# Per-sample channel mixing, ternary two-layer FFN, 4-bit quantisation, residual add

A Trainium2 kernel in Tile, and a series of changes to it. Each change is traced through the code, then its result is given.

Samples go two to a 128-row pair and four pairs to a block, giving sixteen blocks; GpSimd gathers each pair's 64x64 weights into `gather` tiles and `place` copies them into the block-diagonal `diag`, which TensorE multiplies with x. Both FFN weights are ternarised on chip: `mask1` and `signed1` (or `signed2`) build the ternary values, `count1`, `above1` and the sums give alpha, and `widen1` and `widen2` copy 512-column chunks into F32R operands for `layer1` and `layer2`. Block 0 is interleaved with this weight preparation, block 1 and the last three blocks run in `eight`, and blocks 2 to 12 run a seven-product form of the first layer in `seven`. Apart from the instructions of `make_identity`, every engine keeps its own program order through `InOrder`; dependencies between engines, and the reuse of the 20 `big`, 10 `half` and 4 `gather` slots, follow from the order in which the code reads and writes each tile. At the end a global maximum of |y| sets the scale, and each block is rounded through int8, added to x and stored.

## The reference

~~~python
import numpy as np
import jax
import jax.numpy as jnp
def _softmax(x, axis=-1):
    return jax.nn.softmax(x, axis=axis)
def _gelu(x):
    return jax.nn.gelu(x, approximate=True)
def _silu(x):
    return jax.nn.silu(x)
def _sigmoid(x):
    return jax.nn.sigmoid(x)
def _layernorm(x, axis=-1, eps=1e-05):
    m = jnp.mean(x, axis=axis, keepdims=True)
    v = jnp.var(x, axis=axis, keepdims=True)
    return (x - m) / jnp.sqrt(v + eps)
def _scatter_add(tgt, idx, src, axis=0):
    return tgt.at[idx].add(src)
def _segment_sum(src, seg, n):
    return jax.ops.segment_sum(src, seg, n)
kernel_name = 'mk_adaln_ffn_d1_seqx_r4_644fcb'
def setup_inputs(seed: int=0):
    np.random.seed(seed)
    _w = jnp.asarray
    def _rec_inputs():
        import jax
        import jax.numpy as jnp
        _rk = jax.random.key(seed)
        x = -7.109e-05 + 0.9999 * jax.random.normal(jax.random.fold_in(_rk, 1), (128, 64, 512), jnp.float32)
        _lenS = 64 - jax.random.randint(jax.random.fold_in(_rk, 7), (128,), 0, max(1, 64 // 4) + 1, jnp.int32)
        _lenS2 = 64 - jax.random.randint(jax.random.fold_in(_rk, 8), (128,), 0, max(1, 64 // 4) + 1, jnp.int32)
        itok_B_1_198 = jax.random.randint(jax.random.fold_in(_rk, 11), (128,), 1, 199, jnp.int32)
        return (x, itok_B_1_198)
    x, itok_B_1_198 = _rec_inputs()
    def _L0_cond_setup():
        import jax, jax.numpy as jnp
        import numpy as np
        B, C, T = (128, 64, 512)
        S, D = (200, 64)
        key = jax.random.key(seed)
        k1, k2, k3 = jax.random.split(key, 3)
        x = jax.random.normal(k1, (B, C, T), dtype=jnp.float32)
        conditions = jax.random.randint(k2, (B,), 0, S, dtype=jnp.int64)
        weights = jax.random.normal(k3, (S, C, D), dtype=jnp.float32) / jnp.sqrt(jnp.float32(C))
        return {'x': x, 'conditions': conditions, 'weights': weights}
    _L0_cond_all = _L0_cond_setup()
    _L0_cond_in = {k: v for k, v in _L0_cond_all.items() if k in ('weights',)}
    del _L0_cond_all
    def _L0_ffn_setup():
        import jax, jax.numpy as jnp
        import numpy as np
        THRESHOLD = 0.05
        ACT_BITS = 4
        QMAX = 2 ** (ACT_BITS - 1) - 1
        EPS = 1e-08
        def ternarize(W, threshold):
            absW = jnp.abs(W)
            delta = threshold * jnp.max(absW)
            mask = absW > delta
            n = jnp.maximum(jnp.sum(mask), 1)
            alpha = jnp.sum(jnp.where(mask, absW, 0.0)) / n
            Wt = alpha * jnp.sign(W) * mask
            return W + jax.lax.stop_gradient(Wt - W)
        def ternary_linear(x, W, b, threshold=THRESHOLD):
            Wq = ternarize(W, threshold)
            return jnp.einsum('bsd,hd->bsh', x, Wq) + b
        def fp4_activation(x):
            scale = jnp.max(jnp.abs(x)) / QMAX + EPS
            q = jnp.clip(jnp.round(x / scale), -QMAX, QMAX) * scale
            return x + jax.lax.stop_gradient(q - x)
        key = jax.random.key(seed)
        k1, k2, k3, k4, k5 = jax.random.split(key, 5)
        B, S, D, H = (2, 1024, 512, 2048)
        x = jax.random.normal(k1, (B, S, D), dtype=jnp.float32)
        W1 = jax.random.normal(k2, (H, D), dtype=jnp.float32) * (1.0 / np.sqrt(D))
        b1 = jax.random.normal(k3, (H,), dtype=jnp.float32) * 0.02
        W2 = jax.random.normal(k4, (D, H), dtype=jnp.float32) * (1.0 / np.sqrt(H))
        b2 = jax.random.normal(k5, (D,), dtype=jnp.float32) * 0.02
        return {'x': x, 'W1': W1, 'b1': b1, 'W2': W2, 'b2': b2}
    _L0_ffn_all = _L0_ffn_setup()
    _L0_ffn_in = {k: v for k, v in _L0_ffn_all.items() if k in ('W1', 'b1', 'W2', 'b2')}
    del _L0_ffn_all
    return {'x': x, 'itok_B_1_198': itok_B_1_198, 'L0_cond_weights': _L0_cond_in['weights'], 'L0_ffn_W1': _L0_ffn_in['W1'], 'L0_ffn_b1': _L0_ffn_in['b1'], 'L0_ffn_W2': _L0_ffn_in['W2'], 'L0_ffn_b2': _L0_ffn_in['b2']}
def reference(x, itok_B_1_198, L0_cond_weights, L0_ffn_W1, L0_ffn_b1, L0_ffn_W2, L0_ffn_b2):
    import jax
    import jax.numpy as jnp
    def _L0_cond_ref(x, conditions, weights):
        import jax, jax.numpy as jnp
        import numpy as np
        B, C, T = (128, 64, 512)
        S, D = (200, 64)
        w = weights[conditions]
        return jnp.einsum('bct,bcd->bdt', x, w)
    def _L0_ffn_ref(x, W1, b1, W2, b2):
        import jax, jax.numpy as jnp
        import numpy as np
        THRESHOLD = 0.05
        ACT_BITS = 4
        QMAX = 2 ** (ACT_BITS - 1) - 1
        EPS = 1e-08
        def ternarize(W, threshold):
            absW = jnp.abs(W)
            delta = threshold * jnp.max(absW)
            mask = absW > delta
            n = jnp.maximum(jnp.sum(mask), 1)
            alpha = jnp.sum(jnp.where(mask, absW, 0.0)) / n
            Wt = alpha * jnp.sign(W) * mask
            return W + jax.lax.stop_gradient(Wt - W)
        def ternary_linear(x, W, b, threshold=THRESHOLD):
            Wq = ternarize(W, threshold)
            return jnp.einsum('bsd,hd->bsh', x, Wq) + b
        def fp4_activation(x):
            scale = jnp.max(jnp.abs(x)) / QMAX + EPS
            q = jnp.clip(jnp.round(x / scale), -QMAX, QMAX) * scale
            return x + jax.lax.stop_gradient(q - x)
        h = ternary_linear(x, W1, b1)
        h = jax.nn.gelu(h, approximate=False)
        y = ternary_linear(h, W2, b2)
        return fp4_activation(y)
    x = x + _L0_ffn_ref(_L0_cond_ref(x, itok_B_1_198, L0_cond_weights), L0_ffn_W1, L0_ffn_b1, L0_ffn_W2, L0_ffn_b2)
    return x
_drawn_inputs = setup_inputs
def setup_inputs(seed=0):
    import zlib
    import numpy as np
    out = dict(_drawn_inputs(seed))
    spreads = {}
    factors = {}
    for name, (base, spread) in spreads.items():
        noise = np.random.default_rng([zlib.crc32(name.encode()), seed]).standard_normal(out[name].shape)
        drawn = base * np.exp(spread * noise) if base else spread * noise
        out[name] = jnp.asarray(drawn.astype(out[name].dtype))
    for name, factor in factors.items():
        out[name] = (out[name] * factor).astype(out[name].dtype)
    return out
~~~

## The kernel

This version passes the check below.

~~~python
from contextlib import ExitStack
import concourse.bass as bass
import concourse.tile as tile
from concourse import bass_isa, mybir
from concourse._compat import with_exitstack
from concourse.masks import make_identity
F32 = mybir.dt.float32
BF16 = mybir.dt.bfloat16
F32R = mybir.dt.float32r
F8 = mybir.dt.float8e4
I8 = mybir.dt.int8
I32 = mybir.dt.int32
AF = mybir.ActivationFunctionType
ALU = mybir.AluOpType
AX = mybir.AxisListType
PSUM = bass.MemoryType.PSUM
P = 128
THRESHOLD = 0.05
QMAX = 7.0
EPS = 1e-8
class InOrder:
    def __init__(self, tc, engine):
        self._tc, self._engine = tc, engine
    def __getattr__(self, name):
        make = getattr(self._engine, name)
        return lambda *args, **kw: self._tc.keep_in_program_order(make(*args, **kw))
@with_exitstack
def tile_cond_ternary_ffn(
    ctx: ExitStack,
    tc: tile.TileContext,
    x: bass.AP,
    conditions: bass.AP,
    weights: bass.AP,
    W1: bass.AP,
    b1: bass.AP,
    W2: bass.AP,
    b2: bass.AP,
    out: bass.AP,
):
    nc = tc.nc
    pe, act, dve, pool, sp = (
        InOrder(tc, e) for e in (nc.tensor, nc.scalar, nc.vector, nc.gpsimd, nc.sync)
    )
    B, C, T = x.shape
    S, _, D = weights.shape
    NT = T // P
    NH = W1.shape[1]
    assert 2 * C == P and 2 * D == P and C == D and W1.shape == (P, NH, NT, P)
    PAIRS = 4
    BLK = PAIRS * P
    NB = B // (2 * PAIRS)
    NG = 4
    GH = NH // NG
    WCH = GH * T
    LAG = 2
    SEVEN = range(2, 13)
    HALF = BLK // 2
    const = ctx.enter_context(tc.tile_pool(name="const", bufs=1))
    big = ctx.enter_context(tc.tile_pool(name="big", bufs=20))
    gather = ctx.enter_context(tc.tile_pool(name="gather", bufs=PAIRS))
    half = ctx.enter_context(tc.tile_pool(name="half", bufs=10))
    ps_c = ctx.enter_context(tc.tile_pool(name="ps_c", bufs=2, space=PSUM))
    ps_h = ctx.enter_context(tc.tile_pool(name="ps_h", bufs=2, space=PSUM))
    ps_y = ctx.enter_context(tc.tile_pool(name="ps_y", bufs=1, space=PSUM))
    x_blk = x.rearrange("(n j p) c t -> n (p c) j t", j=PAIRS, p=2)
    out_blk = out.rearrange("(n j p) c t -> n (p c) j t", j=PAIRS, p=2)
    def pair_of_pairs(h):
        return slice(h * PAIRS // 2, (h + 1) * PAIRS // 2)
    def load_x(n):
        xt = big.tile([P, PAIRS, T], F32, tag="big", name=f"xt_{n}")
        for h in range(2):
            js = pair_of_pairs(h)
            sp.dma_start(out=xt[:, js, :], in_=x_blk[n][:, js, :])
        return [xt[:, pair_of_pairs(h), :] for h in range(2)]
    def half_x(n, h):
        xt = half.tile([P, PAIRS // 2, T], F32, tag="half", name=f"xt_{n}_{h}")
        sp.dma_start(out=xt, in_=x_blk[n][:, pair_of_pairs(h), :])
        return xt
    def split_x(n):
        return [half_x(n, h) for h in range(2)]
    first = big.tile([P, 4, P], F32, tag="big", name="first")
    cond_i, cond_f, wrap = (first[:, i, : B // 2] for i in range(3))
    cond_i = cond_i.bitcast(I32)
    act.dma_start(out=cond_i, in_=conditions)
    nat1, nat2 = [], []
    PIECES = [[slice(0, GH)], [slice(0, GH)], [slice(0, 2), slice(2, GH)]]
    PIECES.append([slice(0, 2), slice(2, 3), slice(3, GH)])
    W1f = W1.rearrange("p k c h -> p k (c h)")
    for g in range(NG):
        w = big.tile([P, GH, T], F32, tag="big", name=f"nat1_{g}")
        for ks in PIECES[g]:
            sp.dma_start(out=w[:, ks, :], in_=W1f[:, g * GH :, :][:, ks, :])
        nat1.append(w)
    x_next = load_x(0)
    b1t = const.tile([P, NH], F32)
    sp.dma_start(out=b1t, in_=b1)
    for g in range(NG):
        w = big.tile([P, GH, T], F32, tag="big", name=f"nat2_{g}")
        sp.dma_start(out=w, in_=W2[:, g * GH : (g + 1) * GH, :])
        nat2.append(w)
    b2b = const.tile([P, T], F32)
    sp.dma_start(out=b2b, in_=b2.partition_broadcast(P))
    ones_b = const.tile([P, P], BF16)
    pool.memset(ones_b, 1.0)
    ident_f = const.tile([P, P], F32)
    make_identity(nc, ident_f)
    ones_f = const.tile([P, P], F32)
    pool.memset(ones_f, 1.0)
    unused = const.tile([P, 1], F32)
    act.activation(unused, ones_f[:, :1], AF.Gelu)
    chan = const.tile([P, 1], I32)
    for h in range(2):
        pool.iota(chan[h * C : (h + 1) * C, :], pattern=[[0, 1]], base=0, channel_multiplier=1)
    chan_f = const.tile([P, 1], F32)
    dve.tensor_copy(chan_f, chan)
    rows = const.tile([P, B // 2], I32)
    dve.tensor_copy(cond_f, cond_i)
    dve.tensor_scalar(wrap, cond_f, 0.0, float(S), ALU.is_lt, ALU.mult)
    dve.tensor_tensor(cond_f, cond_f, wrap, ALU.add)
    dve.tensor_scalar(cond_f, cond_f, 0.0, float(S - 1), ALU.max, ALU.min)
    dve.tensor_scalar(rows, cond_f, float(C), chan_f, ALU.mult, ALU.add)
    def half_of(h):
        return slice(h * C, (h + 1) * C)
    table = weights.rearrange("s c d -> (s c) d")
    diag = const.tile([P, PAIRS, P], F32)
    pool.memset(diag, 0.0)
    def fetch(n, j):
        pair = n * PAIRS + j
        wg = gather.tile([P, D], F32, tag="wg", name=f"wg_{pair}")
        pool.indirect_dma_start(
            out=wg[:, :],
            out_offset=None,
            in_=table,
            in_offset=bass.IndirectOffsetOnAxis(ap=rows[:, pair : pair + 1], axis=0),
        )
        return wg
    def place(j, wg):
        for h in range(2):
            pool.tensor_copy(diag[half_of(h), j, h * D : (h + 1) * D], wg[half_of(h), :])
    def parts(n):
        return [big.tile([P, NT, BLK], F32R, tag="big", name=f"x{k}_{n}") for k in range(2)]
    def split(src, hi, lo, engine=dve):
        act.copy(hi, src)
        engine.tensor_tensor(lo, src, hi, ALU.subtract)
    def pair_of(xt, j):
        return xt[j // 2][:, j % 2, :]
    def mix(xp, j, pc):
        for c in range(NT):
            pe.matmul(
                out=pc[:, c, :],
                lhsT=xp[:, c * P : (c + 1) * P],
                rhs=diag[:, j, :],
                start=True,
                stop=True,
            )
    def condition(n, j, xp, two):
        pc = ps_c.tile([P, NT, P], F32, tag="pc", name=f"pc_{n}_{j}")
        mix(xp, j, pc)
        split(pc, *(t[:, :, j * P : (j + 1) * P] for t in two))
    def spread(top1, out, wide_top):
        dve.tensor_copy(wide_top, top1.to_broadcast([P, P]))
        tops = ps_c.tile([P, P], F32, tag="pc", name=f"tops_{out.name}")
        pe.transpose(tops, wide_top, ident_f)
        return tops
    def thresholds(w, top, room):
        top1 = const.tile([P, 1], F32, name=f"top1_{w}")
        dve.tensor_reduce(top1, top, AX.X, ALU.max)
        delta = const.tile([P, 1], F32, name=f"delta_{w}")
        tops = spread(top1, delta, room)
        yield
        dve.tensor_reduce(delta, tops, AX.X, ALU.max)
        dve.tensor_scalar(delta, delta, THRESHOLD, None, ALU.mult)
        minus = const.tile([P, 1], F32, name=f"minus_{w}")
        dve.tensor_scalar(minus, delta, -1.0, None, ALU.mult)
        yield delta, minus
    def alpha_of(w, sums, count):
        dve.tensor_scalar(count, count, 1.0, None, ALU.max)
        dve.reciprocal(count, count)
        alpha = const.tile([P, 1], F32, name=f"alpha_{w}")
        dve.tensor_tensor(alpha, sums, count, ALU.mult)
        return alpha
    def flat(w):
        return w.rearrange("p a b -> p (a b)")
    signs = [big.tile([P, 2, WCH], BF16, tag="big", name=f"signs_{i}") for i in range(2)]
    masks = [big.tile([P, 2, WCH], BF16, tag="big", name=f"masks_{i}") for i in range(2)]
    terns = [big.tile([P, 2, WCH], BF16, tag="big", name=f"terns_{i}") for i in range(2)]
    junk = big.tile([P, 2, WCH], BF16, tag="big", name="junk")
    above, above_last = junk[:, 0, :], junk[:, 1, :]
    top_1 = const.tile([P, sum(map(len, PIECES))], F32)
    sums1 = const.tile([P, NG], F32)
    def group1(tiles, g):
        return tiles[g // 2][:, g % 2, :]
    def sign1(g):
        act.activation(group1(signs, g), flat(nat1[g]), AF.Sign)
    def abs1(g):
        if g == NG - 1:
            mags.append(big.tile([P, GH, T], F32, tag="big", name="mag"))
        else:
            mags.append(nat1[g])
        act.activation(flat(mags[g]), flat(nat1[g]), AF.Abs)
    mags = []
    idle = ps_h.tile([P, T], F32, tag="ph", name="idle")
    pool.memset(above[:, :T], 1.0)
    for _ in range(54):
        pe.matmul(out=idle, lhsT=ones_b, rhs=above[:, :T], start=True, stop=True)
    at = 0
    for g in range(NG):
        for ks in PIECES[g]:
            dve.tensor_reduce(
                top_1[:, at : at + 1],
                flat(nat1[g][:, ks, :]),
                AX.X,
                ALU.max,
                apply_absolute_value=True,
            )
            at += 1
        if g < NG - 1:
            sign1(g)
            abs1(g)
    fetched = [fetch(0, j) for j in range(PAIRS)]
    for j in range(PAIRS):
        place(j, fetched[j])
    two_next = parts(0)
    pcs = []
    def mix0(j):
        pc = ps_y.tile([P, NT, P], F32, tag=f"py{j}", name=f"pc_0_{j}")
        mix(pair_of(x_next, j), j, pc)
        pcs.append(pc)
    def hi0(j):
        act.copy(two_next[0][:, :, j * P : (j + 1) * P], pcs[j])
    def lo0(j):
        part = slice(j * P, (j + 1) * P)
        dve.tensor_tensor(
            two_next[1][:, :, part], pcs[j], two_next[0][:, :, part], ALU.subtract
        )
    find = thresholds("w1", top_1, first[:, 3, :P])
    next(find)
    delta1, minus1 = next(find)
    for j in range(PAIRS):
        mix0(j)
    hi0(0)
    hi0(1)
    def mask1(g, part=slice(0, WCH)):
        dve.tensor_scalar(
            group1(masks, g)[:, part], flat(mags[g])[:, part], delta1, None, ALU.is_gt
        )
    def signed1(g, part=slice(0, WCH)):
        dve.tensor_tensor(
            group1(terns, g)[:, part],
            group1(masks, g)[:, part],
            group1(signs, g)[:, part],
            ALU.mult,
        )
    def count1(g, number, first, final):
        for i in range(WCH // T):
            pe.matmul(
                out=number,
                lhsT=ones_b,
                rhs=group1(masks, g)[:, i * T : (i + 1) * T],
                start=(first and i == 0),
                stop=(final and i == WCH // T - 1),
            )
    def above1(g):
        act.activation(
            above, flat(mags[g]), AF.Relu, bias=minus1, accum_out=sums1[:, g : g + 1]
        )
    parts1 = slice(0, WCH // 2), slice(WCH // 2, WCH)
    wf1 = [half.tile([P, 2, NT, P], F32R, tag="half", name=f"wf1_{i}") for i in range(2)]
    w1f = [wf1[i // 2][:, i % 2] for i in range(4)]
    cond = {0: two_next}
    hidden = {}
    wide1 = {}
    wide2 = {}
    ypsum = {}
    ys = []
    ymax = const.tile([P, NB + 1, PAIRS], F32)
    alpha = {}
    def widen1(n, hc):
        if n == 0:
            w = w1f[hc % 4]
            g, i = divmod(hc, GH)
            pool.tensor_copy(flat(w), group1(terns, g)[:, i * T : (i + 1) * T])
        else:
            w = w1f[hc % 2]
            pool.tensor_copy(flat(w), w1t[:, hc])
        wide1[n, hc] = w
    def widen2(n, hc):
        if n == 0 and hc < NH - LAG:
            w = w2f[hc % 4]
        elif n == NB - 1 and hc == NH - 1:
            w = flat(w1f[0])
        else:
            w = w2f[hc % 2]
        if n == 0 and hc < NH - LAG:
            g, i = divmod(hc, GH)
            pool.tensor_copy(w, group1(terns2, g)[:, i * T : (i + 1) * T])
        else:
            pool.tensor_copy(w, w2t[:, hc])
        wide2[n, hc] = w
    def layer1(n, hc, ph, pieces=1, between=None):
        w = wide1.pop((n, hc))
        for i in range(pieces):
            part = slice(i * BLK // pieces, (i + 1) * BLK // pieces)
            for c in range(NT):
                if between is not None and c == NT // 2:
                    between()
                for k in range(2):
                    pe.matmul(
                        out=ph[:, part],
                        lhsT=w[:, c, :],
                        rhs=cond[n][k][:, c, part],
                        start=(c == 0 and k == 0),
                        stop=(c == NT - 1 and k == 1),
                    )
    def bend(n, hc, ph, two, hf, engine=dve):
        act.activation(hf, ph, AF.Gelu, bias=b1t[:, hc : hc + 1], scale=alpha[1])
        if engine is None:
            act.copy(two[0], hf)
            open_low[n, hc] = lambda: dve.tensor_tensor(two[1], hf, two[0], ALU.subtract)
        else:
            split(hf, *two, engine)
        hidden[n, hc] = two
    open_low = {}
    def low(n, hc):
        open_low.pop((n, hc), lambda: None)()
    def layer2(n, hc, js=range(PAIRS)):
        two = hidden[n, hc]
        w = wide2[n, hc]
        if n not in ypsum:
            ypsum[n] = [
                ps_y.tile([P, T], F32, tag=f"py{j}", name=f"py{j}_{n}") for j in range(PAIRS)
            ]
        for j in js:
            for k in range(2):
                pe.matmul(
                    out=ypsum[n][j],
                    lhsT=two[k][:, j * P : (j + 1) * P],
                    rhs=w,
                    start=(hc == 0 and k == 0),
                    stop=(hc == NH - 1 and k == 1),
                )
    def result(n, j):
        if j == 0:
            ys.append(big.tile([P, PAIRS, T], F32, tag="big", name=f"y{n}"))
        dve.scalar_tensor_tensor(
            ys[n][:, j, :], ypsum[n][j], alpha[2], b2b, ALU.mult, ALU.add
        )
    def largest(n, j):
        dve.tensor_reduce(
            ymax[:, n, j : j + 1], ys[n][:, j, :], AX.X, ALU.max, apply_absolute_value=True
        )
    waiting = {}
    pairs0 = {}
    rings = [half.tile([P, 2, BLK], F32, tag="half", name=f"ring_{i}") for i in range(6)]
    ring = [t[:, i, :] for t in rings for i in range(2)]
    def early(hc, between=None):
        slot = (hc + 1) % 5
        if slot < 2:
            ph = ps_h.tile([P, BLK], F32, tag="ph", name=f"ph_0_{hc}")
        else:
            ph = ps_y.tile([P, BLK], F32, tag=f"py{slot - 2}", name=f"ph_0_{hc}")
        layer1(0, hc, ph, 2 if hc == 0 else 1, between)
        waiting[hc] = ph
    def early_bend(hc):
        if hc % 2 == 0:
            pairs0[hc // 2] = big.tile([P, 2, 2, BLK], F32R, tag="big", name=f"h_{hc}")
        two = [pairs0[hc // 2][:, hc % 2, k, :] for k in range(2)]
        on_pool = hc % 2 == 0 and hc < NH - 2
        bend(0, hc, waiting.pop(hc), two, ring[hc % len(ring)], pool if on_pool else None)
    def alpha_1():
        count = const.tile([P, 1], F32, name="count1")
        dve.tensor_reduce(count, number, AX.X, ALU.add)
        yield
        total = ps_c.tile([P, NG], F32, tag="pc", name="total1")
        pe.matmul(out=total, lhsT=ones_f, rhs=sums1, start=True, stop=True)
        count_last = const.tile([P, 1], F32, name="count1_last")
        dve.tensor_reduce(count_last, number_last, AX.X, ALU.add)
        kept = const.tile([P, 1], F32, name="kept1")
        dve.tensor_reduce(kept, total, AX.X, ALU.add)
        dve.scalar_tensor_tensor(kept, count, delta1, kept, ALU.mult, ALU.add)
        dve.tensor_tensor(count, count, count_last, ALU.add)
        alpha[1] = alpha_of("w1", kept, count)
    top_2 = const.tile([P, NG], F32)
    delta = []
    sums2 = const.tile([P, 2, NG], F32)
    terns2 = []
    def group2(g):
        return group1(terns2, g)
    def largest2(g):
        dve.tensor_reduce(
            top_2[:, g : g + 1], flat(nat2[g]), AX.X, ALU.max, apply_absolute_value=True
        )
    def signed2(g):
        delta2, minus2 = delta
        below = junk[:, g % 2, :]
        if g % 2 == 0:
            terns2.append(big.tile([P, 2, WCH], BF16, tag="big", name=f"terns2_{g}"))
        dve.tensor_scalar(below, flat(nat2[g]), minus2, None, ALU.is_lt)
        dve.scalar_tensor_tensor(
            group2(g), flat(nat2[g]), delta2, below, ALU.is_gt, ALU.subtract
        )
    def count2(g):
        act.activation(
            junk[:, g % 2, :], group2(g), AF.Square, accum_out=sums2[:, 1, g : g + 1]
        )
    def sum2(g):
        dve.tensor_tensor_reduce(
            out=flat(nat2[g]),
            in0=flat(nat2[g]),
            in1=group2(g),
            scale=1.0,
            scalar=0.0,
            op0=ALU.mult,
            op1=ALU.add,
            accum_out=sums2[:, 0, g : g + 1],
        )
    def alpha_2():
        total = ps_c.tile([P, 2, NG], F32, tag="pc", name="total2")
        pe.matmul(
            out=total.rearrange("p a g -> p (a g)"),
            lhsT=ones_f,
            rhs=sums2.rearrange("p a g -> p (a g)"),
            start=True,
            stop=True,
        )
        both = const.tile([P, 2], F32, name="both2")
        dve.tensor_reduce(both, total, AX.X, ALU.add)
        alpha[2] = alpha_of("w2", both[:, 0:1], both[:, 1:2])
    fetched = [fetch(1, 0)]
    mask1(0, parts1[0])
    signed1(0, parts1[0])
    widen1(0, 0)
    widen1(0, 1)
    lo0(0)
    lo0(1)
    hi0(2)
    hi0(3)
    lo0(2)
    lo0(3)
    fetched += [fetch(1, 1)]
    early(0)
    early(1)
    mask1(0, parts1[1])
    signed1(0, parts1[1])
    widen1(0, 2)
    widen1(0, 3)
    fetched += [fetch(1, j) for j in range(2, PAIRS)]
    abs1(3)
    for g in range(NG - 1):
        above1(g)
    sign1(3)
    number = ps_y.tile([P, T], F32, tag="py3", name="number")
    count1(0, number, True, False)
    mask1(1)
    signed1(1)
    widen1(0, 4)
    mask1(2)
    mask1(3)
    early(2)
    count1(1, number, False, False)
    count1(2, number, False, True)
    number_last = ps_c.tile([P, T], F32, tag="pc", name="number_last")
    count1(3, number_last, True, True)
    dve.tensor_tensor_reduce(
        out=above_last,
        in0=flat(mags[3]),
        in1=group1(masks, 3),
        scale=1.0,
        scalar=0.0,
        op0=ALU.mult,
        op1=ALU.add,
        accum_out=sums1[:, 3:4],
    )
    find = alpha_1()
    next(find)
    early(3, lambda: next(find, None))
    for j in range(PAIRS):
        place(j, fetched[j])
    signed1(2)
    widen1(0, 5)
    early(4)
    early_bend(0)
    widen1(0, 6)
    wf2 = [half.tile([P, 2, T], F32R, tag="half", name=f"wf2_{i}") for i in range(2)]
    w2f = [wf2[i // 2][:, i % 2, :] for i in range(4)]
    find = thresholds("w2", top_2, above.bitcast(F32)[:, :P])
    def ahead(hc):
        if hc == 11:
            next(find)
    def behind(hc):
        if 5 <= hc < 5 + NG:
            largest2(hc - 5)
        if hc == 9:
            signed1(3)
        if hc == 11:
            delta.extend(next(find))
            signed2(0)
        if hc == 12:
            low(0, 1)
            low(0, 3)
            signed2(1)
        if hc == 14:
            widen2(0, 0)
        if hc == 15:
            widen2(0, 1)
    for hc in range(5, NH):
        ahead(hc)
        early(hc)
        if hc + 2 < NH:
            widen1(0, hc + 2)
        early_bend(hc - 4)
        behind(hc)
    for hc in range(NH - 4, NH):
        early_bend(hc)
    for hc in (5, 7, 9, 11):
        low(0, hc)
    w1t = big.tile([P, NH, T], F8, tag="big", name="w1t")
    x_next = load_x(1)
    def kept(t, g, tiles):
        act.copy(flat(t[:, g * GH : (g + 1) * GH]), group1(tiles, g), saturate=False)
    for hc in range(NH - LAG):
        if hc + 2 < NH - LAG:
            widen2(0, hc + 2)
        layer2(0, hc)
        if hc == 0:
            signed2(2)
        if hc == 1:
            for i in (13, 14, 15):
                low(0, i)
        if hc < NG:
            kept(w1t, hc, terns)
        if hc == 3:
            signed2(3)
        if hc == 4:
            two_next = parts(1)
            w2t = big.tile([P, NH, T], F8, tag="big", name="w2t")
        if 4 <= hc < 4 + 2 * NG:
            g = (hc - 4) // 2
            if hc % 2 == 0:
                count2(g)
            else:
                kept(w2t, g, terns2)
        if hc in (5, 7, 9, 11):
            j = (hc - 5) // 2
            condition(1, j, pair_of(x_next, j), two_next)
            sum2(j)
    cond[1] = two_next
    x_next, two_next, fetched = [], [], []
    hf = ring[:2]
    widen1(1, 0)
    widen2(0, NH - LAG)
    w1p = w1t.rearrange("p (k two) m -> p k two m", two=2)
    a11, a12 = w1p[:, :, 0, : 2 * P], w1p[:, :, 0, 2 * P :]
    a21, a22 = w1p[:, :, 1, : 2 * P], w1p[:, :, 1, 2 * P :]
    extra = {}
    def combine():
        w1s = big.tile([P, NH // 2, 4, 2 * P], F8, tag="big", name="w1s")
        extra["w1s"] = w1s
        s1, s2, s4, s3 = (w1s[:, :, i, :] for i in range(4))
        for out, in0, in1, op in (
            (s1, a21, a22, ALU.add),
            (s2, s1, a11, ALU.subtract),
            (s4, a12, s2, ALU.subtract),
            (s3, a11, a21, ALU.subtract),
        ):
            dve.tensor_tensor(out, in0, in1, op, saturate=False)
            yield
    def groups(k):
        w1s = extra["w1s"]
        return (
            ((0, 0, T, w1t[:, 2 * k]),),
            ((1, 0, T // 2, w1s[:, k, 0]), (1, T // 2, T, w1t[:, 2 * k + 1, T // 2 :])),
            ((2, 0, T, flat(w1s[:, k, 1:3])),),
            ((3, 0, T // 2, w1s[:, k, 3]),),
        )
    def widen7(k, g):
        for i, lo, hi, src in groups(k)[g]:
            pool.tensor_copy(flat(w1f[i])[:, lo:hi], src)
    def parts7(n):
        return (
            big.tile([P, 2, NT, HALF], F32R, tag="big", name=f"xb_{n}"),
            [big.tile([P, 4, 2, HALF], F32R, tag="big", name=f"xt{k}_{n}") for k in range(2)],
            half.tile([P, 2, 2, HALF], F32R, tag="half", name=f"xl_{n}"),
        )
    def condition7(n, j, xp, two):
        xb, xts, xl = two
        cols = slice(j * C, (j + 1) * C)
        pc = ps_c.tile([P, NT, P], F32, tag="pc", name=f"pc_{n}_{j}")
        mix(xp, j, pc)
        t = xp.rearrange("p (a c d) -> p a c d", a=4, c=2)
        b12 = t[:, 3]
        act.copy(b12, pc[:, :2, C:])
        act.copy(xb[:, 0, :, cols], pc[:, :, :C])
        act.copy(xl[:, 0, :, cols], pc[:, 2:, C:])
        dve.tensor_tensor(t[:, 0], b12, pc[:, :2, :C], ALU.subtract)
        dve.tensor_tensor(t[:, 2], pc[:, 2:, C:], b12, ALU.subtract)
        dve.tensor_tensor(t[:, 1], pc[:, 2:, C:], t[:, 0], ALU.subtract)
        dve.tensor_tensor(t[:, 3], pc[:, 2:, :C], t[:, 1], ALU.subtract)
        dve.tensor_tensor(xb[:, 1, :, cols], pc[:, :, :C], xb[:, 0, :, cols], ALU.subtract)
        dve.tensor_tensor(xl[:, 1, :, cols], pc[:, 2:, C:], xl[:, 0, :, cols], ALU.subtract)
        t8 = t.rearrange("p a c d -> p (a c) d")
        hi, lo = (x.rearrange("p a c d -> p (a c) d")[:, :, cols] for x in xts)
        return lambda: split(t8, hi, lo)
    def quarter_x(n, j):
        sp.dma_start(out=extra["x"][:, j % 2, :], in_=x_blk[n][:, j, :])
    def product(out, w, b, first):
        for c in range(2):
            for k in range(2):
                pe.matmul(
                    out=out,
                    lhsT=w[:, c, :],
                    rhs=b[k][:, c, :],
                    start=(first and c == 0 and k == 0),
                    stop=(c == 1 and k == 1),
                    skip_group_check=True,
                )
    def seven(n, k, behind, second):
        xb, xts, xl = cond[n]
        b11, b21 = [xb[:, i, :2] for i in range(2)], [xb[:, i, 2:] for i in range(2)]
        b22 = [xl[:, i] for i in range(2)]
        t1, t2, t3, t4 = ([x[:, q] for x in xts] for q in range(4))
        x, y = extra["xy"] if k % 2 == 0 else extra["xy"][::-1]
        x, y = x[:, :HALF], y[:, :HALF]
        z = extra["z"]
        p4, p5 = z[:, :HALF], z[:, HALF:]
        def tokens(t):
            return t.rearrange("p (j h d) -> p h j d", j=PAIRS, h=2)
        def turned(t):
            return t.rearrange("p (j d) -> p j d", j=PAIRS)
        def bend7(i, h):
            two = half.tile([P, 2, BLK], F32R, tag="half", name=f"h_{n}_{2 * k + i}")
            bend(n, 2 * k + i, h, [two[:, q, :] for q in range(2)], h, None)
        ha, hb = hf[0], hf[1]
        ha_2, hb_2 = tokens(ha), tokens(hb)
        behind(0)
        product(x, w1f[0][:, :2], b11, True)
        act.copy(ha_2[:, 0], turned(x))
        product(p5, w1f[1][:, :2], t1, True)
        product(p4, w1f[1][:, 2:], t4, False)
        product(y, w1f[0][:, 2:], b21, True)
        behind(1)
        dve.tensor_tensor(ha_2[:, 0], turned(y), ha_2[:, 0], ALU.add)
        act.copy(hb_2, z.rearrange("p (h j d) -> p h j d", h=2, j=PAIRS))
        for i in range(4):
            second(i)
        product(x, w1f[2][:, :2], t2, False)
        act.copy(ha_2[:, 1], turned(x))
        product(p5, w1f[2][:, 2:], b22, False)
        behind(2)
        dve.tensor_tensor(ha_2[:, 1], turned(p5), ha_2[:, 1], ALU.add)
        bend7(0, ha)
        for i in range(4, 7):
            second(i)
        behind(3)
        product(x, w1f[3][:, :2], t3, False)
        dve.tensor_tensor(
            hb_2, turned(x).unsqueeze(1).to_broadcast([P, 2, PAIRS, C]), hb_2, ALU.add
        )
        low(n, 2 * k)
        behind(4)
        second(7)
        behind(5)
        return lambda: bend7(1, hb)
    steps = [(n, hc) for n in range(NB) for hc in range(NH)]
    again = []
    dying = [flat(t).bitcast(F32).rearrange("p (j t) -> p j t", j=PAIRS) for t in (w1t, w2t)]
    def lend(t, n, hc):
        if n == NB - 1 and hc % (NH // PAIRS) == NH // PAIRS - 1:
            j = hc // (NH // PAIRS)
            sp.dma_start(out=dying[t][:, j, :], in_=x_blk[3 + t][:, j, :])
    def eight(s):
        n, hc = steps[s]
        if s + 1 < len(steps):
            ahead = steps[s + 1]
            if ahead[0] not in SEVEN:
                widen1(*ahead)
                lend(0, *ahead)
            else:
                for g in (2, 3, 0):
                    widen7(0, g)
        widen2(*steps[s + 1 - LAG])
        lend(1, *steps[s + 1 - LAG])
        if n + 1 < NB:
            if hc == 0:
                if n + 1 == SEVEN[0]:
                    extra["x"] = half.tile([P, 2, T], F32, tag="half", name="x_quarters")
                    for j in range(2):
                        quarter_x(n + 1, j)
                else:
                    x_next.append(load_x(n + 1) if n + 1 < NB - 1 else split_x(n + 1))
                two_next.append(parts7(n + 1) if n + 1 in SEVEN else parts(n + 1))
            if 2 <= hc < 2 + PAIRS:
                fetched.append(fetch(n + 1, hc - 2))
            if 7 <= hc < 7 + PAIRS:
                place(hc - 7, fetched[hc - 7 - PAIRS])
        if n == NB - 1 and hc == 0:
            again.append(load_x(0))
        if n == NB - 1 and hc in (1, 2):
            again.append(split_x(hc))
        ph = ps_h.tile([P, BLK], F32, tag="ph", name=f"ph_{n}_{hc}")
        layer1(n, hc, ph)
        two = half.tile([P, 2, BLK], F32R, tag="half", name=f"h_{n}_{hc}")
        bend(n, hc, ph, [two[:, k, :] for k in range(2)], hf[hc % 2])
        if s + 1 < len(steps) and steps[s + 1][0] in SEVEN and n not in SEVEN:
            widen7(0, 1)
        if n + 1 < NB and 8 <= hc < 8 + PAIRS:
            j = hc - 8
            if n + 1 in SEVEN:
                condition7(n + 1, j, extra["x"][:, j % 2, :], two_next[-1])()
                if j + 2 < PAIRS:
                    quarter_x(n + 1, j + 2)
            else:
                condition(n + 1, j, pair_of(x_next[-1], j), two_next[-1])
            cond[n + 1] = two_next[-1]
        if hc == LAG:
            for j in range(PAIRS):
                largest(n - 1, j)
        if n + 1 == SEVEN[0]:
            if hc == 2:
                extra["making"] = combine()
            if hc in (3, 4, 5, 6):
                next(extra["making"])
        if s == len(steps) - 1:
            return
        if s == NH + 1:
            alpha_2()
        layer2(*steps[s - LAG])
        if steps[s - LAG][1] == NH - 1:
            for j in range(PAIRS):
                result(n - 1, j)
    def pair(n, k, finish):
        s = n * NH + 2 * k
        ahead = (k + 1) % (NH // 2)
        leaves = ahead == 0 and n + 1 not in SEVEN
        before = steps[s - 2], steps[s - 1]
        def second(i):
            layer2(*before[i // PAIRS], [i % PAIRS])
        def results(js):
            if before[1][1] == NH - 1:
                for j in js:
                    result(n - 1, j)
        def behind(i):
            if i == 0:
                finish()
                widen2(*before[1])
                if k == 0:
                    two_next.append(parts7(n + 1) if n + 1 in SEVEN else parts(n + 1))
            if i == 1:
                low(*before[1])
                if leaves:
                    widen1(n + 1, 0)
                else:
                    widen7(ahead, 1)
                    widen7(ahead, 0)
                if k < PAIRS:
                    fetched.append(fetch(n + 1, k))
                if 2 <= k < 2 + PAIRS:
                    place(k - 2, fetched[PAIRS * (n - 1) + k - 2])
            if i == 2:
                if parting:
                    parting.pop()()
                if k == 1:
                    quarter_x(n + 1, 0)
                    quarter_x(n + 1, 1)
                if k in (4, 5):
                    quarter_x(n + 1, k - 2)
                widen2(*steps[s])
                if not leaves:
                    widen7(ahead, 2)
            if i == 3:
                results(range(2))
            if i == 4:
                if not leaves:
                    widen7(ahead, 3)
                if 3 <= k < 3 + PAIRS:
                    xp = extra["x"][:, (k - 3) % 2, :]
                    if n + 1 in SEVEN:
                        parting.append(condition7(n + 1, k - 3, xp, two_next[-1]))
                    else:
                        condition(n + 1, k - 3, xp, two_next[-1])
                    cond[n + 1] = two_next[-1]
                if k in (1, 2):
                    for j in (2 * k - 2, 2 * k - 1):
                        largest(n - 1, j)
            if i == 5:
                results(range(2, PAIRS))
        return seven(n, k, behind, second)
    s = NH
    finish = None
    parting = []
    while s < len(steps):
        n, hc = steps[s]
        if n in SEVEN:
            if s == SEVEN[0] * NH:
                extra["xy"] = [ps_h.tile([P, BLK], F32, tag="ph", name=f"xy_{i}") for i in range(2)]
                extra["z"] = ps_c.tile([P, BLK], F32, tag="pc", name="z")
            finish = pair(n, hc // 2, finish or (lambda: None))
            s += 2
        else:
            if finish is not None:
                finish()
                low(*steps[s - 1])
                finish = None
            eight(s)
            s += 1
    n = NB - 1
    widen2(n, NH - 1)
    lend(1, n, NH - 1)
    again += [[t[:, pair_of_pairs(h), :] for h in range(2)] for t in dying]
    for _ in range(2):
        again.append(load_x(len(again)))
    dve.tensor_reduce(
        ymax[:, NB, 0:1], ymax[:, : NB - 1].rearrange("p n j -> p (n j)"), AX.X, ALU.max
    )
    for j in range(PAIRS):
        for hc in range(NH - 1 - LAG, NH):
            layer2(n, hc, [j])
        y = ypsum[n][j]
        dve.scalar_tensor_tensor(y, y, alpha[2], b2b, ALU.mult, ALU.add)
        dve.tensor_reduce(
            ymax[:, n, j : j + 1], y, AX.X, ALU.max, apply_absolute_value=True
        )
    ymax1 = const.tile([P, 1], F32)
    dve.tensor_reduce(
        ymax1, ymax.rearrange("p n j -> p (n j)")[:, n * PAIRS : NB * PAIRS + 1], AX.X, ALU.max
    )
    scale = const.tile([P, 1], F32, name="scale")
    tops = spread(ymax1, scale, diag[:, 0, :])
    dve.tensor_reduce(scale, tops, AX.X, ALU.max)
    dve.tensor_scalar(scale, scale, 1.0 / QMAX, EPS, ALU.mult, ALU.add)
    inverse = const.tile([P, 1], F32)
    dve.reciprocal(inverse, scale)
    xs = again + [split_x(len(again) + i) for i in range(3)]
    quant = flat(diag).bitcast(I8).rearrange("p (k t) -> p k t", k=PAIRS)
    AHEAD = len(xs)
    for n in range(NB):
        while len(xs) < min(AHEAD + 3 * n // 2, NB):
            xs.append(load_x(len(xs)))
        for h in range(2):
            q = quant[:, h * PAIRS // 2 : (h + 1) * PAIRS // 2, :]
            if n < NB - 1:
                y = res = ys[n][:, pair_of_pairs(h), :]
                act.activation(flat(q), flat(y), AF.Identity, scale=inverse)
                dve.scalar_tensor_tensor(
                    flat(y), flat(q), scale, flat(xs[n][h]), ALU.mult, ALU.add
                )
            else:
                res = xs[n][h]
                for k in range(PAIRS // 2):
                    y = ypsum[n][h * PAIRS // 2 + k]
                    act.activation(q[:, k, :], y, AF.Identity, scale=inverse)
                    dve.scalar_tensor_tensor(
                        res[:, k, :], q[:, k, :], scale, res[:, k, :], ALU.mult, ALU.add
                    )
            pool.dma_start(out=out_blk[n][:, pair_of_pairs(h), :], in_=res)
_INS = [
    "x",
    "itok_B_1_198",
    "L0_cond_weights",
    "L0_ffn_W1",
    "L0_ffn_b1",
    "L0_ffn_W2",
    "L0_ffn_b2",
]
LAID_OUT = {
    "itok_B_1_198": lambda a: a.reshape(-1, 2).T.repeat(P // 2, axis=0),
    "L0_ffn_W1": lambda a: a.reshape(-1, P, a.shape[1] // P, P).transpose(3, 0, 2, 1),
    "L0_ffn_b1": lambda a: a.reshape(-1, P).T,
    "L0_ffn_W2": lambda a: a.reshape(a.shape[0], -1, P).transpose(2, 1, 0),
}
def kernel(**inputs):
    import numpy as np
    import concourse.bacc as bacc
    from concourse.bass_utils import run_bass_kernel_spmd
    nc = bacc.Bacc("TRN2", target_bir_lowering=False, num_devices=1)
    arrays, args = {}, []
    for name in _INS:
        a = np.ascontiguousarray(LAID_OUT.get(name, np.asarray)(np.asarray(inputs[name])))
        arrays[f"in_{name}"] = a
        args.append(
            nc.dram_tensor(
                f"in_{name}", a.shape, mybir.dt.from_np(a.dtype), kind="ExternalInput"
            ).ap()
        )
    shape = inputs["x"].shape
    args.append(nc.dram_tensor("out_0", shape, F32, kind="ExternalOutput").ap())
    with tile.TileContext(nc) as tc:
        tile_cond_ternary_ffn(tc, *args)
    r = run_bass_kernel_spmd(nc, [arrays], core_ids=[0])
    return r.results[0]["out_0"]
~~~

## The check

Each version is built for the chip and then run in the instruction-level simulator with its race detector on. The run must end, and the outputs must be finite and agree with the reference within bounds. A version can fail by a data race (a PSUM bank conflict among them), a semaphore race, a deadlock, NaN or inf, wrong values, a read of memory that it has not written, or a refusal by the build. The simulator fills memory that was never written with NaN and refuses most reads of bytes that still belong to an earlier tile. Tile gives a tile its slot at its first write; tiles of one tag take their slots in the order in which the code first writes them, while other ready work may be reordered; a deadlock over slots is found when the kernel is built.

## Change 1, to the kernel above

~~~diff
--- before.py
+++ after.py
@@ -291,11 +291,7 @@
             w = flat(w1f[0])
         else:
             w = w2f[hc % 2]
-        if n == 0 and hc < NH - LAG:
-            g, i = divmod(hc, GH)
-            pool.tensor_copy(w, group1(terns2, g)[:, i * T : (i + 1) * T])
-        else:
-            pool.tensor_copy(w, w2t[:, hc])
+        pool.tensor_copy(w, w2t[:, hc])
         wide2[n, hc] = w
     def layer1(n, hc, ph, pieces=1, between=None):
         w = wide1.pop((n, hc))
@@ -383,9 +379,9 @@
     top_2 = const.tile([P, NG], F32)
     delta = []
     sums2 = const.tile([P, 2, NG], F32)
-    terns2 = []
+    w2t = big.tile([P, NH, T], F8, tag="big", name="w2t")
     def group2(g):
-        return group1(terns2, g)
+        return flat(w2t[:, g * GH : (g + 1) * GH])
     def largest2(g):
         dve.tensor_reduce(
             top_2[:, g : g + 1], flat(nat2[g]), AX.X, ALU.max, apply_absolute_value=True
@@ -393,11 +389,9 @@
     def signed2(g):
         delta2, minus2 = delta
         below = junk[:, g % 2, :]
-        if g % 2 == 0:
-            terns2.append(big.tile([P, 2, WCH], BF16, tag="big", name=f"terns2_{g}"))
         dve.tensor_scalar(below, flat(nat2[g]), minus2, None, ALU.is_lt)
         dve.scalar_tensor_tensor(
-            group2(g), flat(nat2[g]), delta2, below, ALU.is_gt, ALU.subtract
+            group2(g), flat(nat2[g]), delta2, below, ALU.is_gt, ALU.subtract, saturate=False
         )
     def count2(g):
         act.activation(
@@ -487,11 +481,10 @@
     def ahead(hc):
         if hc == 11:
             next(find)
+            signed1(3)
     def behind(hc):
         if 5 <= hc < 5 + NG:
             largest2(hc - 5)
-        if hc == 9:
-            signed1(3)
         if hc == 11:
             delta.extend(next(find))
             signed2(0)
@@ -516,8 +509,7 @@
         low(0, hc)
     w1t = big.tile([P, NH, T], F8, tag="big", name="w1t")
     x_next = load_x(1)
-    def kept(t, g, tiles):
-        act.copy(flat(t[:, g * GH : (g + 1) * GH]), group1(tiles, g), saturate=False)
+    two_next = parts(1)
     for hc in range(NH - LAG):
         if hc + 2 < NH - LAG:
             widen2(0, hc + 2)
@@ -528,18 +520,13 @@
             for i in (13, 14, 15):
                 low(0, i)
         if hc < NG:
-            kept(w1t, hc, terns)
+            act.copy(
+                flat(w1t[:, hc * GH : (hc + 1) * GH]), group1(terns, hc), saturate=False
+            )
         if hc == 3:
             signed2(3)
-        if hc == 4:
-            two_next = parts(1)
-            w2t = big.tile([P, NH, T], F8, tag="big", name="w2t")
-        if 4 <= hc < 4 + 2 * NG:
-            g = (hc - 4) // 2
-            if hc % 2 == 0:
-                count2(g)
-            else:
-                kept(w2t, g, terns2)
+        if 4 <= hc < 4 + NG:
+            count2(hc - 4)
         if hc in (5, 7, 9, 11):
             j = (hc - 5) // 2
             condition(1, j, pair_of(x_next, j), two_next)
~~~

The change makes `signed2` write the second weight's ternary values straight into the F8 tile `w2t`, dropping `terns2` and `kept`, issues `signed1(3)` from `ahead(11)` instead of `behind(9)`, and creates `parts(1)` earlier. Two things are to be checked: whether `w2t` can get its `big` slot at its new first write, and whether each `widen1(0, hc)` reads a `terns` group that `signed1` has already written.

`w2t` holds 16 x 512 F8 values, 8 KiB a partition, like every other `big` tile but the smaller `first`. Its first write is the `scalar_tensor_tensor` of `signed2(0)` in `behind(11)`. Twenty `big` tiles are written before `early_bend(0)`, then `h_0`, `h_2`, `h_4` and `h_6`, so `w2t` is the 25th for 20 slots. `first`, `xt_0`, the four `nat1` tiles and `mag` have their last readers before the loop over `hc` starts. Seven released slots serve five tiles, so `w2t` gets its slot.

Group 3 of `terns` is `terns[1][:, 1, :]`, and only `signed1(3)` writes it. Each trip runs `ahead(hc)`, `early(hc)`, `widen1(0, hc + 2)`, `early_bend(hc - 4)`, `behind(hc)`. At `hc` = 10 the copy is `widen1(0, 12)`; `divmod(12, 4)` gives (3, 0), so it reads columns 0:512 of group 3. `ahead(11)` belongs to the next trip.

No earlier write exists for that copy to wait on, and `signed1(3)` is ordered behind it as a write after a read. The copy reads unwritten bytes of `terns[1]`; a chip would load stale bytes as weights into `w1f[0]`.

Verdict: it reads memory that it has not written, or goes out of bounds.

Result: the version read memory that it had not written, or went out of bounds.

~~~text
RuntimeError: Attempt to read data for sbuf tensor terns_1_133 (id: 31) accessed memory that's uninitialized
~~~

## Change 2, to the kernel above

This one passes the check and is taken as given; a later change starts from it.

~~~diff
--- before.py
+++ after.py
@@ -252,7 +252,8 @@
             ALU.mult,
         )
     def count1(g, number, first, final):
-        for i in range(WCH // T):
+        n = number.shape[1]
+        for i in range(WCH // n):
             pe.matmul(
                 out=number,
                 lhsT=ones_b,
~~~

## Change 3, on top of change 2

~~~diff
--- before.py
+++ after.py
@@ -257,9 +257,9 @@
             pe.matmul(
                 out=number,
                 lhsT=ones_b,
-                rhs=group1(masks, g)[:, i * T : (i + 1) * T],
+                rhs=group1(masks, g)[:, i * n : (i + 1) * n],
                 start=(first and i == 0),
-                stop=(final and i == WCH // T - 1),
+                stop=(final and i == WCH // n - 1),
             )
     def above1(g):
         act.activation(
@@ -450,7 +450,7 @@
     for g in range(NG - 1):
         above1(g)
     sign1(3)
-    number = ps_y.tile([P, T], F32, tag="py3", name="number")
+    number = ps_y.tile([P, T // 2], F32, tag="py3", name="number")
     count1(0, number, True, False)
     mask1(1)
     signed1(1)
@@ -460,7 +460,7 @@
     early(2)
     count1(1, number, False, False)
     count1(2, number, False, True)
-    number_last = ps_c.tile([P, T], F32, tag="pc", name="number_last")
+    number_last = ps_c.tile([P, T // 2], F32, tag="pc", name="number_last")
     count1(3, number_last, True, True)
     dve.tensor_tensor_reduce(
         out=above_last,
@@ -475,8 +475,6 @@
     find = alpha_1()
     next(find)
     early(3, lambda: next(find, None))
-    for j in range(PAIRS):
-        place(j, fetched[j])
     signed1(2)
     widen1(0, 5)
     early(4)
@@ -491,6 +489,8 @@
     def behind(hc):
         if 5 <= hc < 5 + NG:
             largest2(hc - 5)
+        if 6 <= hc < 6 + PAIRS:
+            place(hc - 6, fetched[hc - 6])
         if hc == 9:
             signed1(3)
         if hc == 11:
~~~

The change halves the width of `number` and `number_last`, lets `count1` step and stop by that width, and moves the four `place` calls for block 1 into `behind` at `hc` 6 to 9. Two things are to be checked: whether the narrower accumulators still sum every column of `masks` once, and whether `diag` holds block 1's rows from `fetched` when `condition(1, j)` reads it.

Both accumulators are now 256 columns wide, so `n` is 256 and `WCH // n` is 8. The slices `i * n : (i + 1) * n` run from 0 to 2048 without gap or overlap, one group per call. `number` takes groups 0, 1 and 2: `start` is set only at group 0 with `i` = 0, `stop` only at group 2 with `i` = 7. As the Trainium skill's page "PSUM — Partial Sum Buffer" states, the first matmul clears the written-bits of its bank and the rest accumulate. No other tile takes tag `py3` meanwhile. A column reaches at most 128 x 8 x 3 = 3072, and `tensor_reduce` adds 256 of them, so the count stays exact. `number_last` gets eight matmuls for group 3, with `start` and `stop` at the ends.

`fetched` holds `fetch(1, 0)` to `fetch(1, 3)` before the loop, and `behind` places them at `hc` 6, 7, 8 and 9. The four `mix0(j)` reads of block 0 come earlier. `condition(1, j)` comes in the following loop at `hc` 5, 7, 9 and 11, so each `mix` waits for its `place`. Block 2 is fetched and placed only later, in `eight`.

Verdict: it passes the check.

Result: the version passed the check.

## Change 4, on top of change 3

~~~diff
--- before.py
+++ after.py
@@ -460,7 +460,7 @@
     early(2)
     count1(1, number, False, False)
     count1(2, number, False, True)
-    number_last = ps_c.tile([P, T // 2], F32, tag="pc", name="number_last")
+    number_last = ps_c.tile([P, T], F32, tag="pc", name="number_last")
     count1(3, number_last, True, True)
     dve.tensor_tensor_reduce(
         out=above_last,
@@ -475,6 +475,8 @@
     find = alpha_1()
     next(find)
     early(3, lambda: next(find, None))
+    for j in range(PAIRS):
+        place(j, fetched[j])
     signed1(2)
     widen1(0, 5)
     early(4)
@@ -486,13 +488,10 @@
     def ahead(hc):
         if hc == 11:
             next(find)
+            signed1(3)
     def behind(hc):
         if 5 <= hc < 5 + NG:
             largest2(hc - 5)
-        if 6 <= hc < 6 + PAIRS:
-            place(hc - 6, fetched[hc - 6])
-        if hc == 9:
-            signed1(3)
         if hc == 11:
             delta.extend(next(find))
             signed2(0)
~~~

The change restores `number_last` to width `T`, moves the `place` calls back to just after `early(3, ...)`, and issues `signed1(3)` from `ahead(11)` instead of `behind(9)`. Two things are to be checked: whether `signed1` has written each group of `terns` by the time `widen1(0, hc)` copies from it, and whether `count1` counts each mask once with `number` and `number_last` of different widths.

`terns[1]` carries groups 2 and 3. `signed1(2)` fills `terns[1][:, 0, :]` before the loop over `hc`, and `signed1(3)`, the sole writer of `terns[1][:, 1, :]`, now runs in `ahead(11)`. Groups 0 to 2 are in time: `widen1(0, 4)` follows `signed1(1)`, and `widen1(0, 8)` at `hc` = 6 follows `signed1(2)`. The trip `hc` = 10, however, calls `widen1(0, 12)`, and `divmod(12, GH)` is (3, 0). That `pool.tensor_copy` takes columns 0:512 of group 3 one trip before `ahead(11)`.

The copy has no earlier write of these bytes to wait for, and the multiply of `signed1(3)` must wait for the copy instead. GpSimd therefore reads memory of `terns[1]` that nothing has written; on a chip `w1f[0]` would receive stale values as weights.

The counts are whole. For `number`, `n` is 256 and each group takes eight matmuls, with `stop` at `i` = 7 of group 2. For `number_last`, `n` is 512, and four matmuls cover group 3, with `stop` at `i` = 3. The fault is the early copy alone.

Verdict: it reads memory that it has not written, or goes out of bounds.

Result: the version read memory that it had not written, or went out of bounds.

~~~text
RuntimeError: Attempt to read data for sbuf tensor terns_1_133 (id: 31) accessed memory that's uninitialized
~~~

## Change 5, to the kernel above

~~~diff
--- before.py
+++ after.py
@@ -291,11 +291,7 @@
             w = flat(w1f[0])
         else:
             w = w2f[hc % 2]
-        if n == 0 and hc < NH - LAG:
-            g, i = divmod(hc, GH)
-            pool.tensor_copy(w, group1(terns2, g)[:, i * T : (i + 1) * T])
-        else:
-            pool.tensor_copy(w, w2t[:, hc])
+        pool.tensor_copy(w, w2t[:, hc])
         wide2[n, hc] = w
     def layer1(n, hc, ph, pieces=1, between=None):
         w = wide1.pop((n, hc))
@@ -383,9 +379,9 @@
     top_2 = const.tile([P, NG], F32)
     delta = []
     sums2 = const.tile([P, 2, NG], F32)
-    terns2 = []
+    w2t = big.tile([P, NH, T], F8, tag="big", name="w2t")
     def group2(g):
-        return group1(terns2, g)
+        return flat(w2t[:, g * GH : (g + 1) * GH])
     def largest2(g):
         dve.tensor_reduce(
             top_2[:, g : g + 1], flat(nat2[g]), AX.X, ALU.max, apply_absolute_value=True
@@ -393,11 +389,9 @@
     def signed2(g):
         delta2, minus2 = delta
         below = junk[:, g % 2, :]
-        if g % 2 == 0:
-            terns2.append(big.tile([P, 2, WCH], BF16, tag="big", name=f"terns2_{g}"))
         dve.tensor_scalar(below, flat(nat2[g]), minus2, None, ALU.is_lt)
         dve.scalar_tensor_tensor(
-            group2(g), flat(nat2[g]), delta2, below, ALU.is_gt, ALU.subtract
+            group2(g), flat(nat2[g]), delta2, below, ALU.is_gt, ALU.subtract, saturate=False
         )
     def count2(g):
         act.activation(
@@ -487,11 +481,10 @@
     def ahead(hc):
         if hc == 11:
             next(find)
+            signed1(3)
     def behind(hc):
         if 5 <= hc < 5 + NG:
             largest2(hc - 5)
-        if hc == 9:
-            signed1(3)
         if hc == 11:
             delta.extend(next(find))
             signed2(0)
@@ -516,8 +509,7 @@
         low(0, hc)
     w1t = big.tile([P, NH, T], F8, tag="big", name="w1t")
     x_next = load_x(1)
-    def kept(t, g, tiles):
-        act.copy(flat(t[:, g * GH : (g + 1) * GH]), group1(tiles, g), saturate=False)
+    two_next = parts(1)
     for hc in range(NH - LAG):
         if hc + 2 < NH - LAG:
             widen2(0, hc + 2)
@@ -528,25 +520,21 @@
             for i in (13, 14, 15):
                 low(0, i)
         if hc < NG:
-            kept(w1t, hc, terns)
+            act.copy(
+                flat(w1t[:, hc * GH : (hc + 1) * GH]), group1(terns, hc), saturate=False
+            )
         if hc == 3:
             signed2(3)
-        if hc == 4:
-            two_next = parts(1)
-            w2t = big.tile([P, NH, T], F8, tag="big", name="w2t")
-        if 4 <= hc < 4 + 2 * NG:
-            g = (hc - 4) // 2
-            if hc % 2 == 0:
-                count2(g)
-            else:
-                kept(w2t, g, terns2)
+        if 4 <= hc < 4 + NG:
+            count2(hc - 4)
         if hc in (5, 7, 9, 11):
             j = (hc - 5) // 2
             condition(1, j, pair_of(x_next, j), two_next)
             sum2(j)
     cond[1] = two_next
     x_next, two_next, fetched = [], [], []
-    hf = ring[:2]
+    rings = half.tile([P, 2, BLK], F32, tag="half", name="ring")
+    hf = [rings[:, i, :] for i in range(2)]
     widen1(1, 0)
     widen2(0, NH - LAG)
     w1p = w1t.rearrange("p (k two) m -> p k two m", two=2)
~~~

The change has `signed2` write F8 values directly into `w2t`, drops `terns2` and `kept`, moves `signed1(3)` to `ahead(11)`, and takes `hf` from a new `half` tile instead of `ring[:2]`. Two things are to be checked: whether the new `ring` tile finds a released `half` slot at its first write, and whether every `terns` group is written before `widen1(0, hc)` reads it.

Ten `half` tiles are written for block 0: two `wf1`, `ring_0` to `ring_5`, two `wf2`. In the first `eight` step `x_quarters` is the eleventh, and the new `ring` tile is the twelfth, first written by the Gelu of `bend`. `early_bend(15)` is the last writer into the old rings, and `low(0, 13)`, `low(0, 14)` and `low(0, 15)` at `hc` = 1 of the second loop are their last readers. With `hf` no longer `ring[:2]`, all six are released, so both new tiles find slots.

The first loop over `hc` comes before that. Its trip order is `ahead(hc)`, `early(hc)`, `widen1(0, hc + 2)`, `early_bend(hc - 4)`, `behind(hc)`. Chunk 12 is the first of group 3, which lies in `terns[1][:, 1, :]`. It is copied at `hc` = 10, while `signed1(3)` is issued at the start of trip 11.

The copy thus precedes the group's only writer, and the dependency drawn between the two makes the writer wait for the reader. `widen1(0, 12)` reads unwritten bytes of `terns[1]`; a chip would feed stale bytes as weights to `layer1`.

Verdict: it reads memory that it has not written, or goes out of bounds.

Result: the version read memory that it had not written, or went out of bounds.

~~~text
RuntimeError: Attempt to read data for sbuf tensor terns_1_133 (id: 31) accessed memory that's uninitialized
~~~

## Change 6, to the kernel above

~~~diff
--- before.py
+++ after.py
@@ -474,8 +474,6 @@
     find = alpha_1()
     next(find)
     early(3, lambda: next(find, None))
-    for j in range(PAIRS):
-        place(j, fetched[j])
     signed1(2)
     widen1(0, 5)
     early(4)
~~~

The change removes the loop that calls `place(j, fetched[j])` for the four pairs of block 1 after `early(3, ...)`, leaving the `fetch(1, j)` calls in place. Two things are to be checked: whether `diag` holds block 1's weights when `condition(1, j)` multiplies by it, and whether the `gather` slots filled by `fetch(1, j)` are released for the fetches of block 2.

`diag` is zeroed once and afterwards, until the last block has been mixed, written only by `place`. For block 0, `place(j, fetched[j])` puts pair `j`, samples 2j and 2j + 1, into `diag[:, j, :]`, and `mix0(j)` reads it. The next calls of `place` stand in `eight` with `n` = 1 at `hc` 7 to 10, and they carry block 2. `condition(1, j)` runs between the two, at `hc` 5, 7, 9 and 11 of the second loop, and its `mix` takes `rhs=diag[:, j, :]`. Samples 8 + 2j and 9 + 2j are therefore multiplied by the weight matrices gathered for samples 2j and 2j + 1.

Each of `wg_4` to `wg_7` now has one access, the gather that writes it. Its slot is released when that DMA is done, so the four fetches of block 2 at `hc` 2 to 5 of `eight` find all four `gather` slots.

Every byte `mix` reads has been written, and every access is ordered, so nothing stops the run. Samples 8 to 15 pass through the FFN with another sample's mixing matrix, and their outputs are wrong.

Verdict: it gives wrong values.

Result: the version gave wrong values.

~~~text
output 0 (128, 64, 512): relative error 1.812e-01 (under 2e-2 is asked for); farthest at (11, 58, 343): -0.9818087816238403 for 2.38615083694458
~~~
